# A change to a kernel

A Trainium2 kernel in Tile. Each change is traced through the code before it is run; then its result is given, and at the end why.

## The inputs

From the reference program:

~~~python
kernel_name = 'mk_recurrent_d1_jaxref_r4_b70172'
_drawn_inputs = setup_inputs
def setup_inputs(seed: int=0):
    np.random.seed(seed)
    _w = jnp.asarray
    def _L0_attn_setup():
        import jax, jax.numpy as jnp
        import numpy as np
        NUM_HEADS = 16
        key = jax.random.key(seed)
        ks = jax.random.split(key, 11)
        B, S, D = (4, 256, 256)
        M = 128
        hd = D // NUM_HEADS
        s = 0.02
        return {'x': jax.random.normal(ks[0], (B, S, D), jnp.float32), 'Wq': jax.random.normal(ks[1], (D, D), jnp.float32) * s, 'bq': jax.random.normal(ks[2], (D,), jnp.float32) * s, 'Wk': jax.random.normal(ks[3], (D, D), jnp.float32) * s, 'bk': jax.random.normal(ks[4], (D,), jnp.float32) * s, 'Wv': jax.random.normal(ks[5], (D, D), jnp.float32) * s, 'bv': jax.random.normal(ks[6], (D,), jnp.float32) * s, 'Wo': jax.random.normal(ks[7], (D, D), jnp.float32) * s, 'bo': jax.random.normal(ks[8], (D,), jnp.float32) * s, 'rel_k': jax.random.normal(ks[9], (2 * M + 1, hd), jnp.float32), 'rel_v': jax.random.normal(ks[10], (2 * M + 1, hd), jnp.float32)}
    _L0_attn_in = _L0_attn_setup()
    def _L0_ffn_setup():
        import jax, jax.numpy as jnp
        import numpy as np
        D = 256
        H = 1024
        E = 8
        B, N = (2, 512)
        key = jax.random.key(seed)
        ks = jax.random.split(key, 5)
        x = jax.random.normal(ks[0], (B, N, D), dtype=jnp.float32)
        W1 = jax.random.normal(ks[1], (E, D, H), dtype=jnp.float32) / np.sqrt(D)
        W2 = jax.random.normal(ks[2], (E, H, D), dtype=jnp.float32) / np.sqrt(H)
        Wg = jax.random.normal(ks[3], (D, E), dtype=jnp.float32) / np.sqrt(D)
        bg = jax.random.normal(ks[4], (E,), dtype=jnp.float32) * 0.01
        return {'x': x, 'W1': W1, 'W2': W2, 'Wg': Wg, 'bg': bg}
    _L0_ffn_in = _L0_ffn_setup()
    _d = {'L0_attn_x': _L0_attn_in['x'], 'L0_attn_Wq': _L0_attn_in['Wq'], 'L0_attn_bq': _L0_attn_in['bq'], 'L0_attn_Wk': _L0_attn_in['Wk'], 'L0_attn_bk': _L0_attn_in['bk'], 'L0_attn_Wv': _L0_attn_in['Wv'], 'L0_attn_bv': _L0_attn_in['bv'], 'L0_attn_Wo': _L0_attn_in['Wo'], 'L0_attn_bo': _L0_attn_in['bo'], 'L0_attn_rel_k': _L0_attn_in['rel_k'], 'L0_attn_rel_v': _L0_attn_in['rel_v'], 'L0_ffn_W1': _L0_ffn_in['W1'], 'L0_ffn_W2': _L0_ffn_in['W2'], 'L0_ffn_Wg': _L0_ffn_in['Wg'], 'L0_ffn_bg': _L0_ffn_in['bg']}
    _x0 = _d['L0_attn_x']
    _d['L0_attn_x'] = jax.random.normal(jax.random.fold_in(jax.random.key(seed), 1), (2, 2048, 256), dtype=_x0.dtype)
    del _x0
    return _d
def setup_inputs(seed=0):
    import zlib
    import numpy as np
    out = dict(_drawn_inputs(seed))
    spreads = {}
    factors = {'L0_attn_Wq': 4.998,
     'L0_attn_bq': 8.0,
     'L0_attn_Wk': 8.0,
     'L0_attn_bk': 64.0,
     'L0_attn_Wv': 8.0,
     'L0_attn_bv': 25.07,
     'L0_attn_bo': 7.984,
     'L0_attn_rel_k': 4.4,
     'L0_ffn_bg': 7.518}
    for name, (base, spread) in spreads.items():
        noise = np.random.default_rng([zlib.crc32(name.encode()), seed]).standard_normal(out[name].shape)
        drawn = base * np.exp(spread * noise) if base else spread * noise
        out[name] = jnp.asarray(drawn.astype(out[name].dtype))
    for name, factor in factors.items():
        out[name] = (out[name] * factor).astype(out[name].dtype)
    return out
~~~

## The kernel

This version passes the check below. Parts that the changes do not touch are left out, as marked.

~~~python
from contextlib import ExitStack
import concourse.bass as bass
import concourse.tile as tile
from concourse import mybir
from concourse._compat import with_exitstack
from concourse.masks import make_identity
F32 = mybir.dt.float32
I32 = mybir.dt.int32
AF = mybir.ActivationFunctionType
ALU = mybir.AluOpType
AX = mybir.AxisListType
PSUM = bass.MemoryType.PSUM
DRAM = bass.MemoryType.DRAM
P = 128
HEADS = 16
HD = 16
HG = 4
NG = HEADS // HG
ONE = 30
RIGHT = 31
SUM = 16
MASS = 17
VW = MASS + 1
LOW = -3.0e38
GREATEST = 1e20
EPS = 1e-5
TB = 512
TE = 256
@with_exitstack
def attn_moe_gate_kernel(
    ctx: ExitStack,
    tc: tile.TileContext,
    x: bass.AP,
    wq: bass.AP,
    wk: bass.AP,
    wv: bass.AP,
    wo: bass.AP,
    bq: bass.AP,
    bk: bass.AP,
    bv: bass.AP,
    bo: bass.AP,
    relk: bass.AP,
    relk_cols: bass.AP,
    ones_rows: bass.AP,
    relv: bass.AP,
    relv_ends: bass.AP,
    relv_cols: bass.AP,
    w1: bass.AP,
    w2: bass.AP,
    wg: bass.AP,
    bg: bass.AP,
    out: bass.AP,
):
    nc = tc.nc
    B, S, D = x.shape
    T = B * S
    E, _, H = w1.shape
    ND, NH, NT = D // P, H // P, T // P
    NC, NQ = S // P, S // TB
    CB = TB // P
    xf = x.flatten_outer_dims()
# ... lines 62 to 147 stand in the diff
                        lhsT=xnT[:, k, t * P : (t + 1) * P],
                        rhs=wg_t[:, k, :],
# ... lines 150 to 165 stand in the diff
        )
        top = ln1.tile([P, NT, 1], F32, name="top")
        nc.vector.tensor_reduce(top, lg, AX.X, ALU.max)
        key = ln1.tile([P, NT, E], F32, name="key")
        nc.vector.tensor_tensor(key, lg, top.to_broadcast([P, NT, E]), ALU.is_equal)
        nc.vector.tensor_tensor(
            key, key, rank.unsqueeze(1).to_broadcast([P, NT, E]), ALU.mult
        )
        top2 = ln1.tile([P, NT, 1], F32, name="top2")
# ... lines 175 to 193 stand in the diff
        step = 1
        while step < NT:
            nxt = ln1.tile([P, NT, E], F32, name=f"run{step}")
            nc.vector.tensor_copy(nxt[:, :step, :], run[:, :step, :])
            nc.vector.tensor_tensor(nxt[:, step:, :], run[:, step:, :], run[:, : NT - step, :], ALU.add)
            run, step = nxt, step * 2
        ni = ln1.tile([P, E], I32, name="ni")
        nc.vector.tensor_scalar(ni, run[:, NT - 1, :], float(TE - 1), None, ALU.add)
        bits = TE.bit_length() - 1
# ... lines 203 to 216 stand in the diff
        nc.vector.tensor_tensor(at, at, first.unsqueeze(1).to_broadcast([P, NT, E]), ALU.add)
        nc.vector.tensor_tensor(at, at, onehot, ALU.mult)
# ... lines 219 to 229 stand in the diff
            ends.unsqueeze(1).to_broadcast([P, NE, E]),
            begin.unsqueeze(2).to_broadcast([P, NE, E]),
            ALU.is_le,
        )
# ... lines 234 to 456 stand in the diff
        with ExitStack() as own:
            _attention(own, again)
    def _attention(own, again):
        accp = own.enter_context(tc.tile_pool(name="sacc", bufs=1))
        gop = own.enter_context(tc.tile_pool(name="gout", bufs=2))
        gpp = own.enter_context(tc.tile_pool(name="gprod", bufs=1))
        kvp = own.enter_context(tc.tile_pool(name="kv", bufs=2))
        qrp = own.enter_context(tc.tile_pool(name="qr", bufs=2))
        rp = own.enter_context(tc.tile_pool(name="r", bufs=3))
        bandp = own.enter_context(tc.tile_pool(name="band", bufs=2))
        wrtp = own.enter_context(tc.tile_pool(name="wrt", bufs=1))
        smp = own.enter_context(tc.tile_pool(name="small", bufs=2))
        exps = own.enter_context(tc.tile_pool(name="exps", bufs=18))
        finp = own.enter_context(tc.tile_pool(name="fin", bufs=2))
        outp = own.enter_context(tc.tile_pool(name="outp", bufs=2))
        scr = own.enter_context(tc.tile_pool(name="scr", bufs=3, space=DRAM))
        sps = own.enter_context(tc.tile_pool(name="sps", bufs=5, space=PSUM))
        avps = own.enter_context(tc.tile_pool(name="avps", bufs=1, space=PSUM))
        mps = own.enter_context(tc.tile_pool(name="mps", bufs=2, space=PSUM))
        own.enter_context(tc.manual_schedule())
        groups, units, chunks, accs = {}, {}, {}, {}
        def load_q(U):
            G, u = divmod(U, NQ)
            b, g = divmod(G, NG)
            q = q_homes[U % 3]
            t0 = b * S + u * TB
            for j in range(HG):
                h = g * HG + j
                nc.sync.dma_start(
                    out=q[32 * j : 32 * j + HD, :], in_=q_d[h * HD : (h + 1) * HD, t0 : t0 + TB]
                )
                nc.sync.dma_start(
                    out=q[32 * j + ONE : 32 * j + 32, :], in_=qx_d[2 * h : 2 * h + 2, t0 : t0 + TB]
                )
            units[U] = {"G": G, "c0": u * CB, "q": q}
        def load_kv(G):
            b, g = divmod(G, NG)
            kT = k_homes[G % 2]
            for j in range(HG):
                h = g * HG + j
                nc.sync.dma_start(
                    out=kT[32 * j : 32 * j + HD, :],
# ... lines 499 to 505 stand in the diff
            if stage == 0:
                yt = gates[i] = gop.tile([P, CB * D], F32, name="yt")
                for c in range(CB):
                    t = i * CB + c
                    nc.gpsimd.indirect_dma_start(
                        out=yt[:, c * D : (c + 1) * D],
                        out_offset=None,
                        in_=ys_d,
                        in_offset=bass.IndirectOffsetOnAxis(ap=slot[:, t : t + 1], axis=0),
                    )
                return
            yt = gates.pop(i)
            gt = gpp.tile([P, CB * D], F32, name="gt2")
            nc.scalar.activation(gt, yt, AF.Tanh, scale=0.5)
            nc.gpsimd.tensor_scalar(gt, gt, 0.5, 0.5, ALU.mult, ALU.add)
            nc.gpsimd.tensor_tensor(gt, gt, yt, ALU.mult)
            nc.sync.dma_start(out=gate_d[:, i * CB * D : (i + 1) * CB * D], in_=gt)
        def chunk_of(n):
            if n not in chunks:
                un = units[n // CB]
                c = un["c0"] + n % CB
                lo, hi = max(c - 1, 0), min(c + 2, NC)
                far = [(a, True) for a in range(lo)] + [(a, False) for a in range(hi, NC)]
                chunks[n] = {
                    "un": un, "gr": groups[un["G"]], "c": c, "i": n % CB, "lo": lo, "hi": hi,
                    "f0": lo - c + 1, "f1": hi - c + 1, "far": far,
                }
            return chunks[n]
        def off_band(n):
            ch = chunk_of(n)
            q, kT, i = ch["un"]["q"], ch["gr"]["kT"], ch["i"]
            banks = -(-len(ch["far"]) // CB)
            most = smp.tile([P, HG, CB], F32, name="most")
            for s in range(banks):
                keys = ch["far"][s * CB : (s + 1) * CB]
                for j in range(HG):
                    ps = sps.tile([P, TB], F32, name="sp")
                    to = 0
                    for left in (True, False):
                        these = [a for a, side in keys if side == left]
                        if these:
                            rows, w = RIGHT if left else RIGHT + 1, len(these) * P
                            nc.tensor.matmul(
                                ps[:, to : to + w],
                                lhsT=q[32 * j : 32 * j + rows, chunk(i)],
                                rhs=kT[32 * j : 32 * j + rows, these[0] * P : these[0] * P + w],
                                start=True,
# ... lines 553 to 556 left out
            nc.vector.tensor_reduce(stat[:, n, :, 1:2], most[:, :, :banks], AX.X, ALU.max)
        def rel_scores(n, j):
# ... lines 559 to 562 left out
            ps = sps.tile([P, TB], F32, name="sp")
# ... lines 564 to 591 left out
        def band_scores(n, j):
# ... lines 593 to 603 left out
            def drain():
                r = ch["r"][:, j, f0 * P : f1 * P]
                nc.vector.tensor_tensor_reduce(
# ... lines 607 to 609 left out
                    scale=1.0,
# ... lines 611 to 622 left out
        def band_weights(n, heads):
            ch = chunk_of(n)
            r, f0, f1 = ch["r"], ch["f0"], ch["f1"]
            for j in heads:
                nc.scalar.activation(
# ... lines 628 to 630 left out
                    bias=shifts[n % (2 * CB)][:, j, ONE : ONE + 1],
# ... lines 632 to 652 left out
        def turn_band(n, part):
# ... lines 654 to 664 left out
            dst = ch["wt"][:, part * HG : (part + 1) * HG, :]
            nc.vector.tensor_copy(dst, ps)
            if part == nf - 1 and f1 == 3:
                ch["wm"] = bandp.tile([P, HG, P], F32, name="wm")
                nc.gpsimd.affine_select(
                    out=ch["wm"],
                    in_=ch["wt"][:, : HG * nf, :].rearrange("p (j f) q -> p j f q", f=nf)[:, :, nf - 1, :],
                    compare_op=ALU.is_ge,
                    fill=0.0,
                    base=0,
                    pattern=[[0, HG], [-1, P]],
                    channel_multiplier=1,
                )
        def turn_rel(n, pair):
# ... lines 679 to 685 left out
            dst = ch["wrt"][:, 2 * pair : 2 * pair + 2, :, :]
# ... lines 687 to 690 left out
        def band_values(n):
# ... lines 692 to 697 left out
            def add(lhsT, rhs, start=False, stop=False):
# ... lines 699 to 715 left out
        def far_tiles(U):
            c0 = units[U]["c0"]
            tiles = [[(kc, 0, TB, RIGHT, 0)] for kc in range(0, c0 - 1)]
# ... lines 719 to 728 left out
        def far_scores(U, tile_, j, exs):
            un = units[U]
            q, kT = un["q"], groups[un["G"]]["kT"]
# ... lines 732 to 745 left out
        def far_values(U, piece, exs):
# ... lines 747 to 749 left out
            cols = MASS if rows == RIGHT else VW
# ... lines 751 to 766 left out
        def finish(U, stage):
            un = units[U]
            o, c0 = un["o"], un["c0"]
            b, g = divmod(un["G"], NG)
            if stage == 0:
# ... lines 772 to 779 left out
                eng = nc.vector if U == NU - 1 else nc.gpsimd
# ... lines 781 to 784 left out
            if g == NG - 1 and stage < 2:
                t0 = b * NC + c0 + 2 * stage
# ... lines 787 to 790 left out
                xt = outp.tile([P, 2, D], F32, name="xo")
# ... lines 792 to 821 left out
            gt, xt = un["ends", stage - 2]
            eng = nc.vector if U == NU - 1 else nc.gpsimd
# ... lines 824 to 863 left out
        while n < NCH or values or any(queues) or n <= NCH + 2 * CB + 1:
            U, i = divmod(n, CB)
            G, m = divmod(n, NC)
            live = n < NCH
            if i == 0 and 0 < U <= NU:
                tiles = far_tiles(U - 1)
# ... lines 870 to 911 left out
            for k in range(steps):
                drains, filled = [], []
# ... lines 914 to 923 left out
                filled = []
# ... lines 925 to 927 left out
                drains = [what(*args) for _, _, what, args, _ in filled]
# ... lines 929 to 939 left out
                for kind, j, _, args, last in filled:
                    if kind == 0 and len(args[3]) == HG and not args[3].get("given"):
                        Uv, t, _, exs = args
                        exs["given"] = True
                        pieces = list(halves(t))
# ... lines 945 to 948 left out
    with (
        tc.tile_pool(name="flag", bufs=1) as fp,
        tc.tile_pool(name="flagps", bufs=1, space=PSUM) as fps,
# ... lines 952 to 958 left out
        ps = fps.tile([P, 1], F32, name="count")
        nc.tensor.matmul(ps, lhsT=every, rhs=least, start=True, stop=True)
# ... lines 961 to 970 left out
def _layout(i):
    import numpy as np
    a = {k[3:]: np.asarray(v) for k, v in i.items()}
    D = a["attn_x"].shape[-1]
    ones_rows = np.zeros((HG, 32), a["attn_bk"].dtype)
# ... lines 976 to 978 left out
    relk = np.zeros((HG, 32, ext.shape[0]), rk.dtype)
    relk[:, :HD, :] = ext.T
    cols = np.zeros((HG, 32, 2), rv.dtype)
# ... lines 982 to 993 left out
        "relk_cols": np.tile(rk[[0, -1]].T, (P // HD, 1)),
# ... lines 995 to 1008 left out
    arrays, args = {}, {}
# ... lines 1010 to 1012 left out
        args[name] = nc.dram_tensor(
            f"in_{name}_dram", a.shape, mybir.dt.from_np(a.dtype), kind="ExternalInput"
        ).ap()
# ... lines 1016 to 1020 left out
~~~

## The check

Each version is built for the chip and then run in the instruction-level simulator with its race detector on. The run must end, and the outputs must be finite and agree with the reference within bounds. A version can fail by a data race, a semaphore race, a deadlock, NaN or inf, wrong values, a read of memory that it has not written, or a refusal by the build. The simulator fills memory that was never written with NaN and refuses most reads of bytes that still belong to an earlier tile. Tile gives a tile its slot at its first write; tiles of one tag take their slots in the order in which the code first writes them, while other ready work may be reordered; a deadlock over slots is found when the kernel is built.

## Change 1, to the kernel above

~~~diff
--- before.py
+++ after.py
@@ -62,86 +62,153 @@
     of = out.flatten_outer_dims()
     const = ctx.enter_context(tc.tile_pool(name="const", bufs=1))
     dram = ctx.enter_context(tc.tile_pool(name="dram", bufs=1, space=DRAM))
-    ident = const.tile([P, P], F32, name="ident")
-    make_identity(nc, ident)
-    eps_t = const.tile([P, 1], F32, name="eps_t")
-    nc.vector.memset(eps_t, EPS)
-    wg_t = const.tile([P, ND, E], F32, name="wg_t")
-    nc.sync.dma_start(out=wg_t, in_=wg.rearrange("(k p) e -> p k e", p=P))
-    bg_t = const.tile([P, E], F32, name="bg_t")
-    nc.sync.dma_start(out=bg_t, in_=bg.partition_broadcast(P))
-    rank = const.tile([P, E], F32, name="rank")
-    for e in range(E):
-        nc.vector.memset(rank[:, e : e + 1], float(E - e))
+    NE = T // TE + E - 1
+    NUSE = NE - 4
+    AE = TE // P
+    NB = NE * AE
+    NCH = B * NG * NC
+    NU = NCH // CB
+    NI = T // TB
+    xn_d = dram.tile([T, D], F32, name="xn_d")
+    gate_d = dram.tile([P, NT * D], F32, name="gate_d")
+    ys_d = dram.tile([NE * TE, D], F32, name="ys_d")
+    q_d = dram.tile([D, T], F32, name="q_d")
+    qx_d = dram.tile([2 * HEADS, T], F32, name="qx_d")
+    k_d = dram.tile([D, T], F32, name="k_d")
+    v_d = dram.tile([NI * P, NG * CB * HG * VW], F32, name="v_d")
+    qr_d = [dram.tile([P, HG * TB], F32, name=f"qr_d{n}") for n in range(3)]
     def load(name, shape, src, pool=const):
         t = pool.tile(shape, F32, name=name)
         nc.gpsimd.dma_start(out=t, in_=src)
         return t
+    ident = const.tile([P, P], F32, name="ident")
+    eps_t = const.tile([P, 1], F32, name="eps_t")
+    wg_t = const.tile([P, ND, E], F32, name="wg_t")
+    bg_t = const.tile([P, E], F32, name="bg_t")
+    rank = const.tile([P, E], F32, name="rank")
     rve = const.tile([P, 2, HD], F32, name="rve")
-    NE = T // TE + E - 1
-    NUSE = NE - 4
-    AE = TE // P
-    gate_d = dram.tile([P, NT * D], F32, name="gate_d")
-    xs_d = dram.tile([NE * TE, D], F32, name="xs_d")
-    ys_d = dram.tile([NE * TE, D], F32, name="ys_d")
-    q_d = dram.tile([D, T], F32, name="q_d")
-    qx_d = dram.tile([2 * HEADS, T], F32, name="qx_d")
-    k_d = dram.tile([D, T], F32, name="k_d")
-    v_d = dram.tile([B * NG * P, NC * HG * VW], F32, name="v_d")
     slot = const.tile([P, NT], I32, name="slot")
+    token = const.tile([P, NB], I32, name="token")
     expert = const.tile([P, NE], I32, name="expert")
     filled = const.tile([P, 1], I32, name="filled")
-    with (
-        tc.tile_pool(name="ln", bufs=6) as lnp,
-        tc.tile_pool(name="ln1", bufs=1) as ln1,
-        tc.tile_pool(name="proj", bufs=2) as prp,
-        tc.tile_pool(name="lnps", bufs=3, space=PSUM) as lnps,
-        tc.tile_pool(name="lgps", bufs=1, space=PSUM) as lgps,
-        tc.tile_pool(name="pps", bufs=4, space=PSUM) as pps,
-    ):
+    vdiff = const.tile([P, 1], F32, name="vdiff")
+    rel0 = const.tile([P, 1], F32, name="rel0")
+    q_homes = [const.tile([P, TB], F32, name=f"qh{n}") for n in range(3)]
+    k_homes = [const.tile([P, S], F32, name=f"kT{n}") for n in range(2)]
+    stat = const.tile([P, NCH, HG, 2], F32, name="stat")
+    sums = const.tile([P, NU, CB, HG], F32, name="sums")
+    zeros = const.tile([P, HG, P], F32, name="zeros")
+    mass = const.tile([P, 32], F32, name="mass")
+    shifts = [const.tile([P, HG, 32], F32, name=f"shift{n}") for n in range(2 * CB)]
+    feeding = ExitStack()
+    feed = feeding.enter_context(tc.tile_pool(name="feed", bufs=2, side="right"))
+    def get_weights(i, pool):
+        e = nc.sync.value_load(expert[0:1, i : i + 1], min_val=0, max_val=E - 1)
+        w1_t = pool.tile([P, ND, H], F32, name="w1_t")
+        nc.sync.dma_start(
+            out=w1_t, in_=w1[bass.ds(e, 1), :, :].rearrange("o (k p) h -> p (o k) h", p=P)
+        )
+        w2_t = pool.tile([P, NH, D], F32, name="w2_t")
+        nc.sync.dma_start(
+            out=w2_t, in_=w2[bass.ds(e, 1), :, :].rearrange("o (k p) d -> p (o k) d", p=P)
+        )
+        return w1_t, w2_t
+    def get_tokens(i, pool):
+        xs = pool.tile([P, AE, D], F32, name="xs")
+        for a in range(AE):
+            n = i * AE + a
+            nc.gpsimd.indirect_dma_start(
+                out=xs[:, a, :],
+                out_offset=None,
+                in_=xn_d,
+                in_offset=bass.IndirectOffsetOnAxis(ap=token[:, n : n + 1], axis=0),
+            )
+        return xs
+    with ExitStack() as own:
+        ln1 = own.enter_context(tc.tile_pool(name="ln1", bufs=1))
+        prp = own.enter_context(tc.tile_pool(name="proj", bufs=2))
+        lnps = own.enter_context(tc.tile_pool(name="lnps", bufs=3, space=PSUM))
+        lgps = own.enter_context(tc.tile_pool(name="lgps", bufs=1, space=PSUM))
+        pps = own.enter_context(tc.tile_pool(name="pps", bufs=4, space=PSUM))
+        lnx = own.enter_context(ExitStack())
+        lnp = lnx.enter_context(tc.tile_pool(name="ln", bufs=4))
+        xtp = lnx.enter_context(tc.tile_pool(name="xt", bufs=6))
+        order = own.enter_context(ExitStack())
+        order.enter_context(tc.manual_schedule())
+        xts = {}
+        def get_x(i):
+            xts[i] = xtp.tile([P, CB, D], F32, name="xt")
+            if i == 0:
+                for c in range(CB):
+                    eng = nc.scalar if c % 2 else nc.sync
+                    eng.dma_start(out=xts[i][:, c, :], in_=xf[c * P : (c + 1) * P, :])
+                return
+            nc.sync.dma_start(
+                out=xts[i], in_=xf[i * TB : (i + 1) * TB, :].rearrange("(c p) d -> p c d", p=P)
+            )
+        for i in range(6):
+            get_x(i)
+            if i == 0:
+                nc.scalar.dma_start(out=wg_t, in_=wg.rearrange("(k p) e -> p k e", p=P))
+                nc.scalar.dma_start(out=bg_t, in_=bg.partition_broadcast(P))
+        make_identity(nc, ident)
+        nc.vector.memset(eps_t, EPS)
+        for e in range(E):
+            nc.vector.memset(rank[:, e : e + 1], float(E - e))
         wq_t = load("wq_t", [P, ND, D], wq.rearrange("(k p) m -> p k m", p=P), ln1)
+        bq_t = load("bq_t", [P, ND], bq, ln1)
         wk_t = load("wk_t", [P, ND, D], wk.rearrange("(k p) m -> p k m", p=P), ln1)
+        bk_t = load("bk_t", [P, ND], bk, ln1)
+        rkc = load("rkc", [P, 2], relk_cols, ln1)
         wv_t = load("wv_t", [P, ND, D], wv.rearrange("(k p) m -> p k m", p=P), ln1)
-        bq_t = load("bq_t", [P, ND], bq, ln1)
-        bk_t = load("bk_t", [P, ND], bk, ln1)
         bvl = load("bvl", [P, HEADS, HD], bv.partition_broadcast(P), ln1)
-        rkc = load("rkc", [P, 2], relk_cols, ln1)
         nc.gpsimd.dma_start(out=rve, in_=relv_ends.partition_broadcast(P))
         xnT = ln1.tile([P, ND, T], F32, name="xnT")
-        xn = ln1.tile([P, NT, D], F32, name="xn")
         plog = lgps.tile([P, NT, E], F32, name="plog")
-        for i in range(T // TB):
-            xt = lnp.tile([P, CB, D], F32, name="xt")
-            nc.sync.dma_start(
-                out=xt, in_=xf[i * TB : (i + 1) * TB, :].rearrange("(c p) d -> p c d", p=P)
-            )
+        before = ln1.tile([P, P], F32, name="before")
+        ones = ln1.tile([P, P], F32, name="ones")
+        begin = ln1.tile([P, NE], F32, name="begin")
+        place = ln1.tile([P, P], I32, name="place")
+        placef = ln1.tile([P, P], F32, name="placef")
+        number = ln1.tile([P, NT], I32, name="number")
+        numberf = ln1.tile([P, NT], F32, name="numberf")
+        right = ln1.tile([P, HEADS], F32, name="right")
+        zq = ln1.tile([HEADS, TB], F32, name="zq")
+        vts = [ln1.tile([P, NG, CB, HG, VW], F32, name=f"vt{n}") for n in range(2)]
+        first = ln1.tile([P, E], F32, name="first")
+        stats = {}
+        def take_stats(i):
             st = lnp.tile([P, CB, 6], F32, name="st")
             mv = lnp.tile([P, CB, 2], F32, name="mv")
             for c in range(CB):
-                nc.vector.bn_stats(out=st[:, c, :], in_=xt[:, c, :])
+                nc.vector.bn_stats(out=st[:, c, :], in_=xts[i][:, c, :])
                 nc.vector.bn_aggr(out=mv[:, c, :], in_=st[:, c, :])
             sd = lnp.tile([P, CB], F32, name="sd")
             nc.scalar.activation(sd, mv[:, :, 1], AF.Sqrt, bias=eps_t)
+            stats[i] = mv, sd
+        def normalise(i):
+            mv, sd = stats.pop(i)
+            xt = xts.pop(i)
             rs = lnp.tile([P, CB], F32, name="rs")
             nc.vector.reciprocal(rs, sd)
+            xn = lnp.tile([P, CB, D], F32, name="xn")
             for c in range(CB):
                 nc.vector.tensor_scalar(
-                    xn[:, i * CB + c, :],
-                    xt[:, c, :],
-                    mv[:, c, 0:1],
-                    rs[:, c : c + 1],
-                    ALU.subtract,
-                    ALU.mult,
-                )
+                    xn[:, c, :], xt[:, c, :], mv[:, c, 0:1], rs[:, c : c + 1],
+                    ALU.subtract, ALU.mult,
+                )
+            nc.sync.dma_start(
+                out=xn_d[i * TB : (i + 1) * TB, :].rearrange("(c p) d -> p c d", p=P), in_=xn
+            )
             for k in range(ND):
                 ps = lnps.tile([P, CB, P], F32, name="tps")
                 for c in range(CB):
-                    nc.tensor.transpose(ps[:, c, :], xn[:, i * CB + c, k * P : (k + 1) * P], ident)
+                    nc.tensor.transpose(ps[:, c, :], xn[:, c, k * P : (k + 1) * P], ident)
                 nc.scalar.copy(
                     xnT[:, k, i * TB : (i + 1) * TB], ps.rearrange("p c q -> p (c q)")
                 )
-            for c in range(CB):
-                t = i * CB + c
+        def logits(i):
+            for t in range(i * CB, (i + 1) * CB):
                 for k in range(ND):
                     nc.tensor.matmul(
                         plog[:, t, :],
@@ -150,16 +217,120 @@
                         start=(k == 0),
                         stop=(k == ND - 1),
                     )
-        zrow = ln1.tile([P, 2, D], F32, name="zrow")
-        nc.gpsimd.memset(zrow, 0.0)
-        for i in range(NE * TE // (2 * P)):
-            nc.sync.dma_start(
-                out=xs_d[i * 2 * P : (i + 1) * 2 * P, :].rearrange("(a p) d -> p a d", p=P), in_=zrow
-            )
-        for i in range(NUSE * TE // (2 * P), NE * TE // (2 * P)):
-            nc.sync.dma_start(
-                out=ys_d[i * 2 * P : (i + 1) * 2 * P, :].rearrange("(a p) d -> p a d", p=P), in_=zrow
-            )
+        qx_heads = qx_d.rearrange("(h two) t -> h two t", two=2)
+        rights, qs = [], {}
+        def project(i, w, a, bias, scale, dst, name):
+            cols = slice(i * TB, (i + 1) * TB)
+            ps = pps.tile([P, TB], F32, name="pp")
+            for k in range(ND):
+                nc.tensor.matmul(
+                    ps,
+                    lhsT=w[:, k, a * P : (a + 1) * P],
+                    rhs=xnT[:, k, cols],
+                    start=(k == 0),
+                    stop=(k == ND - 1),
+                )
+            t = prp.tile([P, TB], F32, name=name)
+            nc.scalar.activation(t, ps, AF.Identity, bias=bias[:, a : a + 1], scale=scale)
+            nc.sync.dma_start(out=dst[a * P : (a + 1) * P, cols], in_=t)
+            return t
+        def queries(i, a):
+            qs[i, a] = project(i, wq_t, a, bq_t, HD**-0.5, q_d, f"q{a}")
+        def keys(i, a):
+            project(i, wk_t, a, bk_t, 1.0, k_d, f"k{a}")
+        def right_rows(i):
+            cols = slice(i * TB, (i + 1) * TB)
+            ps = pps.tile([HEADS, TB], F32, name="pp")
+            for a in range(ND):
+                nc.tensor.matmul(
+                    ps, lhsT=rights[a], rhs=qs.pop((i, a)), start=(a == 0), stop=(a == ND - 1)
+                )
+            rt = prp.tile([HEADS, TB], F32, name="rt")
+            nc.scalar.copy(rt, ps)
+            nc.sync.dma_start(out=qx_heads[:, 1, cols], in_=rt)
+            nc.sync.dma_start(out=qx_heads[:, 0, cols], in_=zq)
+        def values_of(i, half):
+            vt = vts[i % 2]
+            ps = pps.tile([P, 2, HEADS, HD], F32, name="pp")
+            for c in range(2):
+                t0 = i * TB + (2 * half + c) * P
+                for k in range(ND):
+                    nc.tensor.matmul(
+                        ps[:, c, :, :],
+                        lhsT=xnT[:, k, t0 : t0 + P],
+                        rhs=wv_t[:, k, :],
+                        start=(k == 0),
+                        stop=(k == ND - 1),
+                    )
+            for c in range(2):
+                nc.vector.tensor_tensor(
+                    vt[:, :, 2 * half + c, :, :HD],
+                    ps[:, c, :, :].rearrange("p (g j) x -> p g j x", j=HG),
+                    bvl.rearrange("p (g j) x -> p g j x", j=HG),
+                    ALU.add,
+                )
+            if half == 1:
+                nc.sync.dma_start(
+                    out=v_d[i * P : (i + 1) * P, :], in_=vt.rearrange("p g c j x -> p (g c j x)")
+                )
+        pieces = []
+        for i in range(NI):
+            pieces += [(queries, i, 0), (queries, i, 1), (keys, i, 0), (keys, i, 1)]
+            pieces += [(right_rows, i), (values_of, i, 0), (values_of, i, 1)]
+        def work_pieces(n):
+            for what, *args in pieces[:n]:
+                what(*args)
+            del pieces[:n]
+        take_stats(0)
+        for i in range(NI):
+            if i + 6 < NI:
+                get_x(i + 6)
+            if i + 1 < NI:
+                take_stats(i + 1)
+            normalise(i)
+            if i == 0:
+                nc.vector.tensor_scalar(bq_t, bq_t, HD**-0.5, None, ALU.mult)
+                nc.vector.tensor_scalar(bk_t, bk_t, rkc[:, 0:1], None, ALU.add)
+                nc.vector.tensor_tensor(
+                    right, rkc[:, 1:2].to_broadcast([P, HEADS]),
+                    rkc[:, 0:1].to_broadcast([P, HEADS]), ALU.subtract,
+                )
+                for a in range(ND):
+                    r = ln1.tile([P, HEADS], F32, name=f"right{a}")
+                    nc.gpsimd.affine_select(
+                        out=r, in_=right, compare_op=ALU.is_ge, fill=0.0, base=a * P,
+                        pattern=[[-HD, HEADS]], channel_multiplier=1,
+                    )
+                    nc.gpsimd.affine_select(
+                        out=r, in_=r, compare_op=ALU.is_ge, fill=0.0, base=HD - 1 - a * P,
+                        pattern=[[HD, HEADS]], channel_multiplier=-1,
+                    )
+                    rights.append(r)
+                nc.gpsimd.memset(before, 1.0)
+                nc.gpsimd.affine_select(
+                    out=before, in_=before, compare_op=ALU.is_ge, fill=0.0, base=-1,
+                    pattern=[[1, P]], channel_multiplier=-1,
+                )
+                nc.gpsimd.memset(ones, 1.0)
+                nc.gpsimd.memset(zq, 0.0)
+                nc.gpsimd.iota(
+                    begin, pattern=[[TE, NE]], base=0, channel_multiplier=0,
+                    allow_small_or_imprecise_dtypes=True,
+                )
+                nc.gpsimd.iota(place, pattern=[[1, P]], base=0, channel_multiplier=0)
+                nc.gpsimd.iota(number, pattern=[[P, NT]], base=0, channel_multiplier=1)
+                for vt in vts:
+                    nc.gpsimd.memset(vt, 1.0)
+            if i == 1:
+                nc.vector.tensor_tensor(
+                    bvl, bvl, rve[:, 0:1, :].to_broadcast([P, HEADS, HD]), ALU.add
+                )
+            if i > 0:
+                logits(i - 1)
+                work_pieces(1)
+        logits(NI - 1)
+        work_pieces(1)
+        lnx.close()
         lg = ln1.tile([P, NT, E], F32, name="lg")
         nc.vector.tensor_tensor(
             lg, plog, bg_t.unsqueeze(1).to_broadcast([P, NT, E]), ALU.add
@@ -175,19 +346,13 @@
         nc.vector.tensor_reduce(top2, key, AX.X, ALU.max)
         onehot = ln1.tile([P, NT, E], F32, name="onehot")
         nc.vector.tensor_tensor(onehot, key, top2.to_broadcast([P, NT, E]), ALU.is_equal)
-        before = ln1.tile([P, P], F32, name="before")
-        nc.gpsimd.memset(before, 1.0)
-        nc.gpsimd.affine_select(
-            out=before, in_=before, compare_op=ALU.is_ge, fill=0.0, base=-1,
-            pattern=[[1, P]], channel_multiplier=-1,
-        )
-        ones = ln1.tile([P, P], F32, name="ones")
-        nc.gpsimd.memset(ones, 1.0)
+        work_pieces(2)
         flat = onehot.rearrange("p t e -> p (t e)")
         pr = lnps.tile([P, NT, E], F32, name="tps")
         nc.tensor.matmul(pr.rearrange("p t e -> p (t e)"), lhsT=before, rhs=flat, start=True, stop=True)
         pt = lnps.tile([P, NT, E], F32, name="tps")
         nc.tensor.matmul(pt.rearrange("p t e -> p (t e)"), lhsT=ones, rhs=flat, start=True, stop=True)
+        work_pieces(8)
         tot = ln1.tile([P, NT, E], F32, name="tot")
         nc.vector.tensor_copy(tot, pt)
         run = tot
@@ -203,14 +368,12 @@
         nc.vector.tensor_scalar(ni, ni, bits, bits, ALU.arith_shift_right, ALU.logical_shift_left)
         ends = ln1.tile([P, E], F32, name="ends")
         nc.vector.tensor_copy(ends, ni)
-        first = ln1.tile([P, E], F32, name="first")
         nc.vector.memset(first[:, 0:1], 0.0)
         for e in range(1, E):
             nc.vector.tensor_copy(first[:, e : e + 1], ends[:, e - 1 : e])
             nc.vector.tensor_tensor(
                 ends[:, e : e + 1], ends[:, e : e + 1], ends[:, e - 1 : e], ALU.add
             )
-        nc.vector.tensor_copy(filled, ends[:, E - 1 : E])
         at = ln1.tile([P, NT, E], F32, name="at")
         nc.vector.tensor_tensor(at, run, tot, ALU.subtract)
         nc.vector.tensor_tensor(at, pr, at, ALU.add)
@@ -219,11 +382,37 @@
         slotf = ln1.tile([P, NT, 1], F32, name="slotf")
         nc.vector.tensor_reduce(slotf, at, AX.X, ALU.add)
         nc.vector.tensor_copy(slot, slotf[:, :, 0])
-        begin = ln1.tile([P, NE], F32, name="begin")
-        nc.gpsimd.iota(
-            begin, pattern=[[TE, NE]], base=0, channel_multiplier=0,
-            allow_small_or_imprecise_dtypes=True,
+        tables = own.enter_context(tc.tile_pool(name="tables", bufs=1))
+        nc.vector.tensor_copy(placef, place)
+        nc.vector.tensor_copy(numberf, number)
+        half = ln1.tile([P, NT], I32, name="half")
+        blockf = ln1.tile([P, NT, 1], F32, name="blockf")
+        nc.vector.tensor_scalar(half, slot, 7, None, ALU.arith_shift_right)
+        nc.vector.tensor_copy(blockf[:, :, 0], half)
+        spot = ln1.tile([P, NT, 1], F32, name="spot")
+        nc.vector.tensor_scalar(half, half, 7, None, ALU.logical_shift_left)
+        nc.vector.tensor_tensor(half, slot, half, ALU.subtract)
+        nc.vector.tensor_copy(spot[:, :, 0], half)
+        inblock = tables.tile([P, NT, NB], F32, name="inblock")
+        nc.vector.tensor_tensor(
+            inblock,
+            placef[:, :NB].unsqueeze(1).to_broadcast([P, NT, NB]),
+            blockf.to_broadcast([P, NT, NB]),
+            ALU.is_equal,
         )
+        nc.vector.tensor_tensor(
+            inblock, inblock, numberf.unsqueeze(2).to_broadcast([P, NT, NB]), ALU.mult
+        )
+        atplace = tables.tile([P, NT, P], F32, name="atplace")
+        ptok = lnps.tile([P, NB], F32, name="tps")
+        for i in range(NI):
+            ts = slice(i * CB, (i + 1) * CB)
+            nc.vector.tensor_tensor(
+                atplace[:, ts, :],
+                placef.unsqueeze(1).to_broadcast([P, CB, P]),
+                spot[:, ts, :].to_broadcast([P, CB, P]),
+                ALU.is_equal,
+            )
         over = ln1.tile([P, NE, E], F32, name="over")
         nc.vector.tensor_tensor(
             over,
@@ -234,223 +423,120 @@
         expf = ln1.tile([P, NE, 1], F32, name="expf")
         nc.vector.tensor_reduce(expf, over, AX.X, ALU.add)
         nc.vector.tensor_scalar(expert, expf[:, :, 0], float(E - 1), None, ALU.min)
-        scattered = []
+        nc.vector.tensor_copy(filled, ends[:, E - 1 : E])
         for t in range(NT):
-            put = nc.gpsimd.indirect_dma_start(
-                out=xs_d,
-                out_offset=bass.IndirectOffsetOnAxis(ap=slot[:, t : t + 1], axis=0),
-                in_=xn[:, t, :],
-                in_offset=None,
-            ).ins
-            if scattered:
-                tc.declare_no_dep(put, scattered[-1], reason="slots differ")
-            scattered.append(put)
-        nc.vector.tensor_scalar(bq_t, bq_t, HD**-0.5, None, ALU.mult)
-        nc.vector.tensor_scalar(bk_t, bk_t, rkc[:, 0:1], None, ALU.add)
-        nc.vector.tensor_tensor(
-            bvl, bvl, rve[:, 0:1, :].to_broadcast([P, HEADS, HD]), ALU.add
-        )
-        right = ln1.tile([P, HEADS], F32, name="right")
-        nc.vector.tensor_tensor(
-            right, rkc[:, 1:2].to_broadcast([P, HEADS]), rkc[:, 0:1].to_broadcast([P, HEADS]),
-            ALU.subtract,
-        )
-        rights = []
-        for a in range(ND):
-            r = ln1.tile([P, HEADS], F32, name=f"right{a}")
-            nc.gpsimd.affine_select(
-                out=r, in_=right, compare_op=ALU.is_ge, fill=0.0, base=a * P,
-                pattern=[[-HD, HEADS]], channel_multiplier=1,
-            )
-            nc.gpsimd.affine_select(
-                out=r, in_=r, compare_op=ALU.is_ge, fill=0.0, base=HD - 1 - a * P,
-                pattern=[[HD, HEADS]], channel_multiplier=-1,
-            )
-            rights.append(r)
-        zq = ln1.tile([HEADS, TB], F32, name="zq")
-        nc.gpsimd.memset(zq, 0.0)
-        qx_heads = qx_d.rearrange("(h two) t -> h two t", two=2)
-        vts = []
-        for n in range(2):
-            vt = ln1.tile([P, CB, HEADS, VW], F32, name=f"vt{n}")
-            nc.gpsimd.memset(vt, 1.0)
-            vts.append(vt)
-        for i in range(T // TB):
-            cols = slice(i * TB, (i + 1) * TB)
-            def project(w, a, bias, scale, dst, name):
-                ps = pps.tile([P, TB], F32, name="pp")
-                for k in range(ND):
-                    nc.tensor.matmul(
-                        ps,
-                        lhsT=w[:, k, a * P : (a + 1) * P],
-                        rhs=xnT[:, k, cols],
-                        start=(k == 0),
-                        stop=(k == ND - 1),
-                    )
-                t = prp.tile([P, TB], F32, name=name)
-                nc.scalar.activation(t, ps, AF.Identity, bias=bias[:, a : a + 1], scale=scale)
-                nc.sync.dma_start(out=dst[a * P : (a + 1) * P, cols], in_=t)
-                return t
-            qs = [project(wq_t, a, bq_t, HD**-0.5, q_d, f"q{a}") for a in range(ND)]
-            ps = pps.tile([HEADS, TB], F32, name="pp")
-            for a in range(ND):
-                nc.tensor.matmul(ps, lhsT=rights[a], rhs=qs[a], start=(a == 0), stop=(a == ND - 1))
-            rt = prp.tile([HEADS, TB], F32, name="rt")
-            nc.scalar.copy(rt, ps)
-            nc.sync.dma_start(out=qx_heads[:, 1, cols], in_=rt)
-            nc.sync.dma_start(out=qx_heads[:, 0, cols], in_=zq)
-            for a in range(ND):
-                project(wk_t, a, bk_t, 1.0, k_d, f"k{a}")
-            vt = vts[i % 2]
-            for half in range(2):
-                ps = pps.tile([P, 2, HEADS, HD], F32, name="pp")
-                for c in range(2):
-                    t0 = i * TB + (2 * half + c) * P
-                    for k in range(ND):
-                        nc.tensor.matmul(
-                            ps[:, c, :, :],
-                            lhsT=xnT[:, k, t0 : t0 + P],
-                            rhs=wv_t[:, k, :],
-                            start=(k == 0),
-                            stop=(k == ND - 1),
-                        )
-                nc.vector.tensor_tensor(
-                    vt[:, 2 * half : 2 * half + 2, :, :HD],
-                    ps,
-                    bvl.unsqueeze(1).to_broadcast([P, 2, HEADS, HD]),
-                    ALU.add,
-                )
-            b, c0 = divmod(i * CB, NC)
-            for g in range(NG):
-                G = b * NG + g
-                nc.sync.dma_start(
-                    out=v_d[G * P : (G + 1) * P, c0 * HG * VW : (c0 + CB) * HG * VW].rearrange(
-                        "p (c j x) -> p c j x", c=CB, j=HG
-                    ),
-                    in_=vt[:, :, g * HG : (g + 1) * HG, :],
-                )
-    wo_t = load("wo_t", [P, NG, D], wo.rearrange("(g p) m -> p g m", p=P))
-    bo_t = load("bo_t", [P, D], bo.partition_broadcast(P))
-    relk_t = load("relk_t", [P, TB], relk)
-    rvd = load("rvd", [P, 2, HD], relv.rearrange("(a p) d -> p a d", p=P))
-    rvc = load("rvc", [P, 2], relv_cols)
-    ones_r = load("ones_r", [P, 1], ones_rows)
-    vdiff = const.tile([P, 1], F32, name="vdiff")
-    nc.vector.tensor_tensor(vdiff, rvc[:, 1:2], rvc[:, 0:1], ALU.subtract)
-    with (
-        tc.tile_pool(name="setup", bufs=1) as sup,
-        tc.tile_pool(name="setupps", bufs=2, space=PSUM) as supps,
-    ):
-        into = sup.tile([P, HG, 32], F32, name="into")
+            nc.tensor.matmul(
+                ptok, lhsT=atplace[:, t, :], rhs=inblock[:, t, :], start=(t == 0),
+                stop=(t == NT - 1),
+            )
+        nc.vector.tensor_copy(token, ptok)
+        inputs = [get_tokens(i, feed) for i in range(2)]
+        weights = [get_weights(i, feed) for i in range(2)]
+        wo_t = load("wo_t", [P, NG, D], wo.rearrange("(g p) m -> p g m", p=P))
+        bo_t = load("bo_t", [P, D], bo.partition_broadcast(P))
+        relk_t = load("relk_t", [P, TB], relk)
+        rvd = load("rvd", [P, 2, HD], relv.rearrange("(a p) d -> p a d", p=P))
+        rvc = load("rvc", [P, 2], relv_cols)
+        ones_r = load("ones_r", [P, 1], ones_rows)
+        nc.gpsimd.memset(zeros, 0.0)
+        into = tables.tile([P, HG, 32], F32, name="into")
         nc.gpsimd.memset(into, 0.0)
+        for t in q_homes:
+            nc.gpsimd.memset(t, 0.0)
+        nc.gpsimd.memset(stat, LOW)
+        nc.gpsimd.memset(mass, 0.0)
+        nc.gpsimd.memset(mass[:, MASS : MASS + 1], 1.0)
+        for z in shifts:
+            nc.gpsimd.memset(z, 0.0)
+        work_pieces(len(pieces) - 3)
+        nc.vector.tensor_tensor(vdiff, rvc[:, 1:2], rvc[:, 0:1], ALU.subtract)
         for j in range(HG):
             nc.vector.tensor_copy(
                 into[32 * j : 32 * j + 32, j, MASS : MASS + 1], vdiff[32 * j : 32 * j + 32, :]
             )
         for g in range(NG):
-            ps = supps.tile([P, D], F32, name="so")
+            ps = lnps.tile([P, D], F32, name="tps")
             nc.tensor.matmul(
                 ps, lhsT=into.rearrange("p j i -> p (j i)"), rhs=wo_t[:, g, :], start=True, stop=True
             )
             nc.vector.tensor_tensor(wo_t[:, g, :], ps, wo_t[:, g, :], ALU.add)
-    rel0 = const.tile([P, 1], F32, name="rel0")
-    nc.vector.tensor_copy(rel0, relk_t[:, 0:1])
-    nc.vector.tensor_scalar(relk_t, relk_t, rel0, None, ALU.subtract)
-    nc.vector.tensor_tensor(rvd, rvd, rve[:, 0:1, :].to_broadcast([P, 2, HD]), ALU.subtract)
-    q_homes, k_homes = [], []
-    for n in range(3):
-        t = const.tile([P, TB], F32, name=f"q{n}")
-        nc.gpsimd.memset(t, 0.0)
-        q_homes.append(t)
-    for n in range(2):
-        t = const.tile([P, S], F32, name=f"kT{n}")
-        nc.vector.tensor_copy(t, ones_r.to_broadcast([P, S]))
-        k_homes.append(t)
-    NCH = B * NG * NC
-    NU = NCH // CB
-    stat = const.tile([P, NCH, HG, 2], F32, name="stat")
-    nc.gpsimd.memset(stat, LOW)
-    sums = const.tile([P, NU, CB, HG], F32, name="sums")
-    zeros = const.tile([P, HG, P], F32, name="zeros")
-    nc.gpsimd.memset(zeros, 0.0)
-    mass = const.tile([P, 32], F32, name="mass")
-    nc.gpsimd.memset(mass, 0.0)
-    nc.gpsimd.memset(mass[:, MASS : MASS + 1], 1.0)
-    shifts = []
-    for n in range(2 * CB):
-        z = const.tile([P, HG, 32], F32, name=f"shift{n}")
-        nc.gpsimd.memset(z, 0.0)
-        shifts.append(z)
-    qr_d = []
-    for n in range(3):
-        z = dram.tile([P, HG * TB], F32, name=f"qr_d{n}")
-        nc.sync.dma_start(out=z.rearrange("p (j r) -> p j r", r=TB)[:, :, :P], in_=zeros)
-        qr_d.append(z)
-    after = mybir.DependencyInfo(mybir.DependencyClass.Sync, mybir.DependencyReason.DATA)
-    def work(tiles):
-        with ExitStack() as own:
-            _work(own, tiles)
-    def _work(own, tiles):
-        wep = own.enter_context(tc.tile_pool(name="wexp", bufs=2))
-        hidp = own.enter_context(tc.tile_pool(name="hid", bufs=2))
-        xps = own.enter_context(tc.tile_pool(name="xps", bufs=2, space=PSUM))
-        hps = own.enter_context(tc.tile_pool(name="hps", bufs=4, space=PSUM))
-        yps = own.enter_context(tc.tile_pool(name="yps", bufs=2, space=PSUM))
-        for i in tiles:
-            e = nc.sync.value_load(expert[0:1, i : i + 1], min_val=0, max_val=E - 1)
-            w1_t = wep.tile([P, ND, H], F32, name="w1_t")
+        nc.vector.tensor_copy(rel0, relk_t[:, 0:1])
+        nc.vector.tensor_scalar(relk_t, relk_t, rel0, None, ALU.subtract)
+        nc.vector.tensor_tensor(rvd, rvd, rve[:, 0:1, :].to_broadcast([P, 2, HD]), ALU.subtract)
+        work_pieces(len(pieces))
+        for z in qr_d:
+            nc.sync.dma_start(out=z.rearrange("p (j r) -> p j r", r=TB)[:, :, :P], in_=zeros)
+        for i in range(NUSE, NE):
             nc.sync.dma_start(
-                out=w1_t, in_=w1[bass.ds(e, 1), :, :].rearrange("o (k p) h -> p (o k) h", p=P)
-            )
-            w2_t = wep.tile([P, NH, D], F32, name="w2_t")
-            nc.sync.dma_start(
-                out=w2_t, in_=w2[bass.ds(e, 1), :, :].rearrange("o (k p) d -> p (o k) d", p=P)
-            )
-            rows_i = slice(i * TE, (i + 1) * TE)
-            xs = hidp.tile([P, AE, D], F32, name="xs")
-            get = nc.scalar.dma_start(
-                out=xs, in_=xs_d[rows_i, :].rearrange("(a p) d -> p a d", p=P)
-            ).ins
-            for put in scattered:
-                tc.add_manual_dep(get, put.name, after, reason="xs_d")
-            ps = xps.tile([P, ND, TE], F32, name="xp")
-            for k in range(ND):
+                out=ys_d[i * TE : (i + 1) * TE, :].rearrange("(a p) d -> p a d", p=P),
+                in_=zeros.rearrange("p j q -> p (j q)").rearrange("p (a d) -> p a d", d=D),
+            )
+        for t in k_homes:
+            nc.vector.tensor_copy(t, ones_r.to_broadcast([P, S]))
+    def work(tiles, weights, inputs, feed):
+        with (
+            tc.tile_pool(name="hid", bufs=2, reuse_waits="tile") as hidp,
+            tc.tile_pool(name="xps", bufs=2, space=PSUM) as xps,
+            tc.tile_pool(name="hps", bufs=4, space=PSUM) as hps,
+            tc.tile_pool(name="yps", bufs=2, space=PSUM) as yps,
+            tc.manual_schedule(),
+        ):
+            def turn(xs):
+                ps = xps.tile([P, ND, TE], F32, name="xp")
+                for k in range(ND):
+                    for a in range(AE):
+                        nc.tensor.transpose(
+                            ps[:, k, a * P : (a + 1) * P], xs[:, a, k * P : (k + 1) * P], ident
+                        )
+                xsT = hidp.tile([P, ND, TE], F32, name="xsT")
+                nc.vector.tensor_copy(xsT, ps)
+                return xsT
+            if not inputs:
+                inputs = [get_tokens(i, feed) for i in tiles[:2]]
+                weights = [get_weights(i, feed) for i in tiles[:2]]
+            xsT = turn(inputs.pop(0))
+            for n, i in enumerate(tiles):
+                w1_t, w2_t = weights.pop(0)
+                hT = hidp.tile([P, NH, TE], F32, name="hT")
+                for h in range(0, NH, 2):
+                    ps = hps.tile([P, 2, TE], F32, name="hp")
+                    for m in range(2):
+                        for k in range(ND):
+                            nc.tensor.matmul(
+                                ps[:, m, :],
+                                lhsT=w1_t[:, k, (h + m) * P : (h + m + 1) * P],
+                                rhs=xsT[:, k, :],
+                                start=(k == 0),
+                                stop=(k == ND - 1),
+                            )
+                    nc.scalar.activation(hT[:, h : h + 2, :], ps, AF.Gelu_apprx_tanh)
+                if inputs:
+                    xsT = turn(inputs.pop(0))
+                if n + 2 < len(tiles):
+                    inputs.append(get_tokens(tiles[n + 2], feed))
+                yp = yps.tile([P, AE, D], F32, name="yp")
                 for a in range(AE):
-                    nc.tensor.transpose(
-                        ps[:, k, a * P : (a + 1) * P], xs[:, a, k * P : (k + 1) * P], ident
-                    )
-            xsT = hidp.tile([P, ND, TE], F32, name="xsT")
-            nc.vector.tensor_copy(xsT, ps)
-            hT = hidp.tile([P, NH, TE], F32, name="hT")
-            for h in range(0, NH, 2):
-                ps = hps.tile([P, 2, TE], F32, name="hp")
-                for n in range(2):
-                    for k in range(ND):
+                    for h in range(NH):
                         nc.tensor.matmul(
-                            ps[:, n, :],
-                            lhsT=w1_t[:, k, (h + n) * P : (h + n + 1) * P],
-                            rhs=xsT[:, k, :],
-                            start=(k == 0),
-                            stop=(k == ND - 1),
+                            yp[:, a, :],
+                            lhsT=hT[:, h, a * P : (a + 1) * P],
+                            rhs=w2_t[:, h, :],
+                            start=(h == 0),
+                            stop=(h == NH - 1),
                         )
-                nc.scalar.activation(hT[:, h : h + 2, :], ps, AF.Gelu_apprx_tanh)
-            yp = yps.tile([P, AE, D], F32, name="yp")
-            for a in range(AE):
-                for h in range(NH):
-                    nc.tensor.matmul(
-                        yp[:, a, :],
-                        lhsT=hT[:, h, a * P : (a + 1) * P],
-                        rhs=w2_t[:, h, :],
-                        start=(h == 0),
-                        stop=(h == NH - 1),
-                    )
-            ys = hidp.tile([P, AE, D], F32, name="ys")
-            nc.vector.tensor_copy(ys, yp)
-            nc.scalar.dma_start(out=ys_d[rows_i, :].rearrange("(a p) d -> p a d", p=P), in_=ys)
-    work(range(NUSE))
+                if n + 2 < len(tiles):
+                    weights.append(get_weights(tiles[n + 2], feed))
+                ys = hidp.tile([P, AE, D], F32, name="ys")
+                nc.vector.tensor_copy(ys, yp)
+                nc.scalar.dma_start(
+                    out=ys_d[i * TE : (i + 1) * TE, :].rearrange("(a p) d -> p a d", p=P), in_=ys
+                )
+    work(list(range(NUSE)), weights, inputs, feed)
+    feeding.close()
     slots = nc.values_load(filled[0:1, 0:1], min_val=T, max_val=NE * TE)
     with tc.If(slots > NUSE * TE):
-        work(range(NUSE, NE))
+        with tc.tile_pool(name="feed2", bufs=2) as feed2:
+            work(list(range(NUSE, NE)), [], [], feed2)
     def chunk(c):
         return slice(c * P, (c + 1) * P)
     def attention(again):
@@ -499,7 +585,13 @@
                     in_=k_d[h * HD : (h + 1) * HD, b * S : (b + 1) * S],
                 )
             v = kvp.tile([P, NC, HG, VW], F32, name="v")
-            nc.sync.dma_start(out=v.rearrange("p c j x -> p (c j x)"), in_=v_d[G * P : (G + 1) * P, :])
+            w = CB * HG * VW
+            for i in range(NQ):
+                n = b * NQ + i
+                nc.sync.dma_start(
+                    out=v[:, i * CB : (i + 1) * CB, :, :].rearrange("p c j x -> p (c j x)"),
+                    in_=v_d[n * P : (n + 1) * P, g * w : (g + 1) * w],
+                )
             groups[G] = {"kT": kT, "v": v}
         gates = {}
         def gate(i, stage):
~~~

### Trace

1. Hunks in order, with B=2, S=2048, D=256, T=4096, E=8, H=1024, so ND=2, NH=8, NT=32, NC=16, NQ=4, CB=4, NE=23, NUSE=19, NB=46, NCH=128, NU=32, NI=8.
 - Setup: constants hoisted. `xn_d` replaces `xs_d`, `v_d` stays [1024, 1152] in a new layout, and `token` [P, 46] and the right-hand `feed` pool are new.
 - Norm phase: manual order; `xt` 6 slots, `ln` 4 slots, projections cut into 56 `pieces`.
 - Routing: `place`, `number`, `inblock`, `atplace` and `ptok` invert `slot` into `token`.
 - Setup products: `into`, `wo_t`, homes and zeros now use `tps` and `tables`.
 - `work`: gathers by `token`, prefetching two tiles ahead.
 - `load_kv`: four DMAs for `v`.

2. Does `token` hold the right row? `number` is 128t+p. `xn_d[i * TB : ...]` with "(c p) d" puts token 128t+p on that row. `blockf` is slot>>7, copied out before `half` is shifted back. `spot` is slot minus the block start. `ptok[m, n]` sums atplace[p,t,m]·inblock[p,t,n] over p and t. Slots are unique, so one term survives. An empty place gives 0, a legal row whose result no slot reads. Values up to 4095 stay exact in fp32 and in the int32 copy.

3. Are the `ptok` flags sound? 32 matmuls, `start=(t == 0)`, one bank, 46 columns. The `tps` tag has 3 banks: `pr`, `pt`, `ptok`. The next `tps` writer is the `wo_t` update, which can take a slot whose reader comes earlier in the code. In `plog` each t's k pair finishes before the next start. The Trainium skill's PSUM page says `first_mm` clears bits and not data, so finished columns stay. `values_of` uses two successive groups in one bank in the same way.

4. PSUM totals: 3+1+4 = 8 banks in the first phase; 2+4+2 = 8 in `work`. Each tile is at most 2048 bytes.

5. SBUF in the first phase, bytes per partition, while `ln` and `xt` are open.
 - const: homes 6144+16384, `stat` 4096, `sums` 2048, `zeros` 2048, `shifts` 4096, `wo_t` 4096, `bo_t` 1024, `relk_t` 2048, small ones about 1632: 43616.
 - feed: 2·(8192+8192+2048) = 36864.
 - ln1: `xnT` 32768, weights 6144, `vts` 9216, run tiles 5120, four 1024 routing tiles, `at` 1024, `zq` 2048, the rest about 5400: 65824.
 - proj: 5·2048·2 = 20480.
 - ln 4·4288 = 17152; xt 6·4096 = 24576.
 The sum is 208512 against about 208 KiB, leaving about 4,300. `tables`, 5888+16384+512 = 22784, opens after `lnx.close()` in place of 41728. It fits.

6. Does the seventh `xt` tile lock? At i=0, `get_x(6)` is written before `normalise(0)`, the last reader of xt0, and there are 6 slots. The sync queue must hold that DMA until Vector's four `tensor_scalar` instructions are done. What do those need? `mv`, `sd` and xt0, all from earlier loads, plus an `xn` slot, free on the first trip. `take_stats(1)` before them needs xt1, already issued. No Vector or Scalar instruction ahead of the release needs a sync instruction behind `get_x(6)`; the `xn_d` store comes after. At i=1, `get_x(7)` waits for `normalise(1)` likewise, and later trips load nothing. With order kept per engine there is no cycle. If the manual order were one global sequence there would be; the printed lines do not decide this, so it stays the leading doubt.

7. Run of pieces: i=1..7 takes pieces 0..6, all of block 0, whose `xnT` was written by `normalise(0)`. `rights`, scaled `bq_t`, `bk_t` and `zq` are set at i=0. `bvl` gets its addition at i=1, before `values_of(0, 0)` at i=6. After `logits(7)` come 1, 2, 8, then all but 3, then the rest. Each `qs` entry is popped by `right_rows(i)`, three pieces after `queries(i, 1)` and before q0 of block i+2, so two `prp` slots suffice.

8. Does `v` keep its layout? A `v_d` row is (g c j x), so group g starts at 288g, with w = 4·4·18 = 288. `load_kv` reads rows n = 4b+i, columns g·w, into chunks 4i to 4i+3. Columns 16 and 17 come from the memset of 1.0. The sum in `values_of` has three free dims and only `ps` in PSUM, legal for Vector.

9. `work` trips. n=0: weights 0 popped; xs1 turned after the hidden matmuls; tokens of tile 2 enter xs0's slot, already read; weights of tile 2 follow the last matmul on weights 0. A middle trip, n=9, repeats that. n=17 turns xs18 and fetches nothing; n=18 finds `inputs` empty and pops the last weights. In the conditional call both lists start empty and are filled from `feed2`. Releases precede requests here.

10. Removed waits: `scattered` with its manual deps ordered `xs_d`. The gather now names the `xn_d` tile, so its dependence on the eight stores is tracked. No printed line still uses `after`; some attention lines are left out. `ys_d` rows of tiles 19..22 come from `zeros`, [P, 512] seen as two rows of 256, after its memset.

11. Do GpSimd instructions reach PSUM? Its memsets, iotas and selects touch only SBUF; `token` is copied out by Vector. Pool closing is last-opened-first on the left, and `feed` is on the other side.

12. Weighing: no certain fault was found. The riskiest new access is the reuse of xt0's slot by `get_x(6)`; it closes because the `tensor_scalar` reads in `normalise(0)` depend on nothing queued behind it. Next is the margin of about 4,300 bytes. The forecast is that the version will pass, a build-time slot deadlock being the likeliest alternative.

Verdict before the run: it passes the check (chance of passing: 77 in 100).

### Result

The version passed the check.

## Why change 1 passed

A near version read memory that it had not written, or went out of bounds:

~~~text
RuntimeError: Attempt to read data for sbuf tensor vt0_181 (id: 58) accessed memory that's partially uninitialized
~~~

From that version to this one:

~~~diff
--- before.py
+++ after.py
@@ -320,4 +320,10 @@
                 nc.gpsimd.iota(place, pattern=[[1, P]], base=0, channel_multiplier=0)
                 nc.gpsimd.iota(number, pattern=[[P, NT]], base=0, channel_multiplier=1)
+                for vt in vts:
+                    nc.gpsimd.memset(vt, 1.0)
+            if i == 1:
+                nc.vector.tensor_tensor(
+                    bvl, bvl, rve[:, 0:1, :].to_broadcast([P, HEADS, HD]), ALU.add
+                )
             if i > 0:
                 logits(i - 1)
@@ -425,9 +431,4 @@
             )
         nc.vector.tensor_copy(token, ptok)
-        nc.vector.tensor_tensor(
-            bvl, bvl, rve[:, 0:1, :].to_broadcast([P, HEADS, HD]), ALU.add
-        )
-        for vt in vts:
-            nc.gpsimd.memset(vt, 1.0)
         inputs = [get_tokens(i, feed) for i in range(2)]
         weights = [get_weights(i, feed) for i in range(2)]
~~~

The easiest place to break is the order between the `pieces` and their setup. `values_of` writes only `[..., :HD]` of `vt`, yet its store `v_d[i * P : (i + 1) * P, :]` reads all of it, columns `SUM` and `MASS` included. Only `nc.gpsimd.memset(vt, 1.0)` fills those two.

The loop runs one piece at each trip from i = 1 to 7. Pieces 5 and 6 are `values_of(0, 0)` at i = 6 and `values_of(0, 1)` at i = 7, where `vt0` is stored. Here the memset stands in the `if i == 0:` body, six trips before the first `values_of`.

In the near version it stood after `nc.vector.tensor_copy(token, ptok)`. By then 7 + 1 + 2 + 8 = 18 pieces had been written, so both blocks 0 and 1 were stored first. Tile derives waits from the order in which accesses are written and cannot make a read wait for a later write. The message says `vt0_181` is "partially uninitialized"; the reader is likely that store, though the message does not name it.

The moved `bvl` addition has the same order fault: blocks 0 and 1 would lack the `rve` term, finite but wrong (not run). The deciding rules come from the code and the message: a DMA store that reads an unwritten byte of its SBUF tile is refused.

On a chip. No chip run of this version is shown, and a pass in the simulator leaves that open.

The trace in hindsight. The forecast was right. Step 7 decided most of it: it ran the pieces trip by trip and placed the `bvl` addition at i = 1 before `values_of(0, 0)` at i = 6. It did not place the `vt` memset. Step 8 says only "Columns 16 and 17 come from the memset of 1.0", without asking whether that memset precedes the first store, so the risk that the near version met was half closed. Step 12 named other places as riskiest. One statement in step 1 was false, without effect: it has homes and zeros use `tps` and `tables`, but `q_homes`, `k_homes` and `zeros` are `const` tiles, as step 5 counts them. The pass settles for the build and simulator the doubt over `get_x(6)` under the manual order, and the margin of about 4,300 bytes. Step 10 noted that some attention lines are left out.

To carry over. When work is cut into pieces and pulled earlier among other phases, count which piece runs on which trip. Check that every one-time fill or in-place bias update it relies on, including columns that the piece itself never writes, is written in the code before that trip.
